# Contiguous loading of the expert matrices with a de-interleaving PSUM copy, bias split moved to GpSimd, and later slots for two front-end steps

A Trainium2 kernel in raw Bass, reviewed for correctness before it was run.

## The reference

~~~python
import numpy as np
import jax
import jax.numpy as jnp
def _softmax(x, axis=-1):
    return jax.nn.softmax(x, axis=axis)
def _gelu(x):
    return jax.nn.gelu(x, approximate=True)
def _silu(x):
    return jax.nn.silu(x)
def _sigmoid(x):
    return jax.nn.sigmoid(x)
def _layernorm(x, axis=-1, eps=1e-05):
    m = jnp.mean(x, axis=axis, keepdims=True)
    v = jnp.var(x, axis=axis, keepdims=True)
    return (x - m) / jnp.sqrt(v + eps)
def _scatter_add(tgt, idx, src, axis=0):
    return tgt.at[idx].add(src)
def _segment_sum(src, seg, n):
    return jax.ops.segment_sum(src, seg, n)
kernel_name = 'mk_adaln_ffn_d1_seqx_r2_bef02c'
def setup_inputs(seed: int=0):
    np.random.seed(seed)
    _w = jnp.asarray
    def _rec_inputs():
        import jax
        import jax.numpy as jnp
        _rk = jax.random.key(seed)
        x = -0.000125 + 0.9999 * jax.random.normal(jax.random.fold_in(_rk, 1), (8, 512, 2048), jnp.float32)
        _lenS = 512 - jax.random.randint(jax.random.fold_in(_rk, 7), (8,), 0, max(1, 512 // 4) + 1, jnp.int32)
        _lenS2 = 512 - jax.random.randint(jax.random.fold_in(_rk, 8), (8,), 0, max(1, 512 // 4) + 1, jnp.int32)
        itok_B_3_7 = jax.random.randint(jax.random.fold_in(_rk, 11), (8,), 3, 8, jnp.int32)
        return (x, itok_B_3_7)
    x, itok_B_3_7 = _rec_inputs()
    def _L0_cond_setup():
        import jax, jax.numpy as jnp
        import numpy as np
        RANK = 16
        ALPHA = 16.0
        SCALING = ALPHA / RANK
        N_ADAPTERS = 8
        IN_F = 2048
        OUT_F = 2048
        BATCH = 4
        SEQ = 1024
        key = jax.random.key(seed)
        kx, ka, kb, ki = jax.random.split(key, 4)
        x = jax.random.normal(kx, (BATCH, SEQ, IN_F), dtype=jnp.float32)
        A = jax.random.normal(ka, (N_ADAPTERS, OUT_F, RANK), dtype=jnp.float32) * 0.02
        B = jax.random.normal(kb, (N_ADAPTERS, RANK, IN_F), dtype=jnp.float32) * 0.02
        adapter_ids = jax.random.randint(ki, (BATCH,), 0, N_ADAPTERS, dtype=jnp.int32)
        return {'x': x, 'A': A, 'B': B, 'adapter_ids': adapter_ids}
    _L0_cond_all = _L0_cond_setup()
    _L0_cond_in = {k: v for k, v in _L0_cond_all.items() if k in ('A', 'B')}
    del _L0_cond_all
    def _L0_ffn_setup():
        import jax, jax.numpy as jnp
        import numpy as np
        TOP_K = 2
        SCALING = 32.0 / 64.0
        key = jax.random.key(seed)
        ks = jax.random.split(key, 6)
        Bsz, S, Din, Dout, R, E = (4, 1024, 2048, 2048, 64, 16)
        x = jax.random.normal(ks[0], (Bsz, S, Din), dtype=jnp.float32)
        base_w = jax.random.normal(ks[1], (Dout, Din), dtype=jnp.float32) * 0.02
        base_b = jax.random.normal(ks[2], (Dout,), dtype=jnp.float32) * 0.02
        A = jax.random.normal(ks[3], (R, Din), dtype=jnp.float32) * (1.0 / np.sqrt(Din))
        B = jax.random.normal(ks[4], (E, Dout, R), dtype=jnp.float32) * 0.02
        router_w = jax.random.normal(ks[5], (E, Din), dtype=jnp.float32) * 0.02
        return {'x': x, 'base_w': base_w, 'base_b': base_b, 'A': A, 'B': B, 'router_w': router_w}
    _L0_ffn_all = _L0_ffn_setup()
    _L0_ffn_in = {k: v for k, v in _L0_ffn_all.items() if k in ('base_w', 'base_b', 'A', 'B', 'router_w')}
    del _L0_ffn_all
    return {'x': x, 'itok_B_3_7': itok_B_3_7, 'L0_cond_A': _L0_cond_in['A'], 'L0_cond_B': _L0_cond_in['B'], 'L0_ffn_base_w': _L0_ffn_in['base_w'], 'L0_ffn_base_b': _L0_ffn_in['base_b'], 'L0_ffn_A': _L0_ffn_in['A'], 'L0_ffn_B': _L0_ffn_in['B'], 'L0_ffn_router_w': _L0_ffn_in['router_w']}
def reference(x, itok_B_3_7, L0_cond_A, L0_cond_B, L0_ffn_base_w, L0_ffn_base_b, L0_ffn_A, L0_ffn_B, L0_ffn_router_w):
    import jax
    import jax.numpy as jnp
    def _L0_cond_ref(x, A, B, adapter_ids):
        import jax, jax.numpy as jnp
        import numpy as np
        RANK = 16
        ALPHA = 16.0
        SCALING = ALPHA / RANK
        N_ADAPTERS = 8
        IN_F = 2048
        OUT_F = 2048
        BATCH = 4
        SEQ = 1024
        B_sel = B[adapter_ids]
        A_sel = A[adapter_ids]
        Bx = jnp.einsum('bni,bri->bnr', x, B_sel)
        out = jnp.einsum('bnr,bor->bno', Bx, A_sel)
        return out * SCALING
    def _L0_ffn_ref(x, base_w, base_b, A, B, router_w):
        import jax, jax.numpy as jnp
        import numpy as np
        TOP_K = 2
        SCALING = 32.0 / 64.0
        base_out = jnp.einsum('bsi,oi->bso', x, base_w) + base_b
        res_hidden = jnp.einsum('bsi,ri->bsr', x, A)
        logits = jnp.einsum('bsi,ei->bse', x, router_w)
        probs = jax.nn.softmax(logits, axis=-1)
        topw, topi = jax.lax.top_k(probs, TOP_K)
        topw = topw / (jnp.sum(topw, axis=-1, keepdims=True) + 1e-06)
        num_experts = B.shape[0]
        combine = jnp.sum(jax.nn.one_hot(topi, num_experts, dtype=x.dtype) * topw[..., None], axis=-2)
        delta = jnp.einsum('bse,bsr,eor->bso', combine, res_hidden, B)
        return base_out + delta * SCALING
    x = x + _L0_ffn_ref(_L0_cond_ref(x, L0_cond_A, L0_cond_B, itok_B_3_7), L0_ffn_base_w, L0_ffn_base_b, L0_ffn_A, L0_ffn_B, L0_ffn_router_w)
    return x
_drawn_inputs = setup_inputs
def setup_inputs(seed=0):
    import zlib
    import numpy as np
    out = dict(_drawn_inputs(seed))
    spreads = {}
    factors = {'L0_ffn_base_b': 2.768, 'L0_ffn_A': 8.0, 'L0_ffn_B': 8.0, 'L0_ffn_router_w': 8.0}
    for name, (base, spread) in spreads.items():
        noise = np.random.default_rng([zlib.crc32(name.encode()), seed]).standard_normal(out[name].shape)
        drawn = base * np.exp(spread * noise) if base else spread * noise
        out[name] = jnp.asarray(drawn.astype(out[name].dtype))
    for name, factor in factors.items():
        out[name] = (out[name] * factor).astype(out[name].dtype)
    return out
~~~

## The kernel before

This version passed the check below.

~~~python
from contextlib import ExitStack
import concourse.bass as bass
from concourse import mybir
F32 = mybir.dt.float32
F32R = mybir.dt.float32r
I32 = mybir.dt.int32
U32 = mybir.dt.uint32
ALU = mybir.AluOpType
ACT = mybir.ActivationFunctionType
AX = mybir.AxisListType
P = 128
BANK = 512
RING = 4
def adaln_ffn(nc, x, itok, cond_A, cond_B, base_w, base_b, ffn_A, ffn_B, router_w, out):
    NB, T, D = x.shape
    NAD, _, RK = cond_A.shape
    E, O, R = ffn_B.shape
    NT = T // P
    NC = D // BANK
    KD = D // P
    KC = KD // NC
    OC = O // BANK
    EH = E // 2
    NP = E // 2
    MT = OC * NT
    assert T == BANK and NB * RK == P and 2 * R == P and EH * RK == P and D == O
    W_GROUPS = O // (NT * P)
    B_GROUPS = 2
    X_GROUP0 = W_GROUPS + B_GROUPS
    TB_S, TB_R, TB = D // P * RK, D // P * RK + 2 * RK, D // P * RK + 3 * RK
    x_v = x.rearrange("b (t p) d -> b p t d", p=P)
    out_v = out.rearrange("b (t p) d -> b p t d", p=P)
    w_v = base_w.rearrange("(g t p) d -> g p t d", t=NT, p=P)
    bexp_v = ffn_B.rearrange("e (c t p) r -> c t p e r", t=NT, p=P)
    condA_v = cond_A.rearrange("n (c p s) k -> n p c (s k)", p=P, s=KC)
    with ExitStack() as ctx:
        def sb(name, shape, dt=F32):
            return ctx.enter_context(nc.sbuf_tensor(name, shape, dt))
        def sem(name):
            return ctx.enter_context(nc.semaphore(name))
        g_dram = nc.dram_tensor("g_hilo", (2, P, O), F32, kind="Internal").ap()
        xbuf = [sb(f"xbuf{q}", [P, NT, D]) for q in range(2)]
        bexpT = sb("bexpT", [P, NP, O])
        h_r = sb("h_r", [P, 2, 2, 2, BANK], F32R)
        u_r = sb("u_r", [P, 2, 2, 2, T], F32R)
        sbx_r = sb("sbx_r", [P, 2, T], F32R)
        gm_r = sb("gm_r", [P, 2, O], F32R)
        xT = sb("xT", [P, RING, T])
        table = sb("table", [P, NB, TB])
        cur = sb("cur", [P, 2, TB])
        tmp = sb("tmp", [P, 2, T])
        bxp = tmp[:, 0, :]
        bx = sb("bx", [P, T])
        ident = sb("ident", [P, P])
        spread = sb("spread", [P, P])
        iota_e = sb("iota_e", [P, E])
        tok = sb("tok", [1, NB], I32)
        mx = sb("mx", [P, NT])
        ex = sb("ex", [P, NT, E])
        ssum = sb("ssum", [P, NT])
        rs = sb("rs", [P, NT])
        top = sb("top", [P, NT, 8])
        sel = xT[:, 0, 0:NT * 2 * E].rearrange("p (t k e) -> p t k e", t=NT, k=2)
        comb = xT[:, 1, 0:NT * E].rearrange("p (t e) -> p t e", t=NT)
        wt2 = xT[:, 1, 128:128 + 2 * NT].rearrange("p (t k) -> p t k", t=NT)
        topf = xT[:, 1, 256:256 + 2 * NT].rearrange("p (t k) -> p t k", t=NT)
        topi = xT[:, 1, 384:384 + 8 * NT].bitcast(U32).rearrange("p (t k) -> p t k", t=NT)
        combk = xT[:, 2:4, :].rearrange("p a (t e k) -> p (a t) e k", e=E, k=RK)
        flat = bexpT[:, :, :].rearrange("p a o -> p (a o)")
        def carve(at, n):
            return flat[:, at:at + n]
        condb_n = carve(0, D)
        ffna_n = carve(D, D)[0:R + E, :]
        conda_n = carve(3 * D, D).rearrange("p (b c s k) -> p b c s k", b=NB, c=NC, s=KC)
        ffnaT = carve(4 * D, KD * (R + E)).rearrange("p (j m) -> p j m", j=KD)
        sum16 = carve(5 * D, RK)
        grT = carve(7 * D, NB * P)[0:E, :].rearrange("e (b g u k) -> e b g u k", b=NB, u=2, k=RK)
        bias_n = carve(6 * D, O)
        a_r = u_r[:, :, :, :, :].rearrange("p q l h t -> p (q l h t)").rearrange("p (l j m) -> p l j m", l=2, j=KD)
        wT_r = h_r[:, :, :, :, :].rearrange("p s l h o -> p (s l h) o").rearrange("p (n l) o -> p n l o", n=RING)
        ps = ctx.enter_context(nc.psum_tensor("ps", [P, 8, BANK], F32))
        XP, HB, ACC, MISC, BXB = 0, 2, 4, 6, 7
        s_const, s_idn, s_sum, s_iota = sem("const"), sem("idn"), sem("sum16"), sem("iota")
        s_tok, s_conda, s_condb, s_small, s_bias = sem("tok"), sem("conda"), sem("condb"), sem("small"), sem("bias")
        s_asked = sem("conda_asked")
        s_load = [[sem(f"load{q}{c}") for c in range(NC)] for q in range(2)]
        s_store = [sem(f"store{c}") for c in range(OC)]
        s_gst, s_gm = sem("g_stored"), [sem("gm0"), sem("gm1")]
        s_biashi, s_biaslo = sem("bias_hi"), sem("bias_lo")
        s_ahi, s_alo = sem("a_hi"), sem("a_lo")
        s_wt, s_whi, s_wlo, s_wmm = sem("w_transposed"), sem("w_hi"), sem("w_lo"), sem("w_used")
        s_ghi, s_glo = sem("g_hi"), sem("g_lo")
        s_st, s_se = sem("small_transposed"), sem("small_copied")
        s_sm, s_grs, s_sel, s_table = sem("ga_gr"), sem("gr_copied"), sem("gr_spread"), sem("table_done")
        s_bt, s_be = sem("b_transposed"), [sem("b_even"), sem("b_odd")]
        s_cur = sem("cur")
        s_xt, s_xe, s_bxq = sem("x_transposed"), sem("xT_copied"), sem("bx_quad")
        s_bxp, s_lg, s_rep, s_bx = sem("bx_partial"), sem("logits"), sem("bx_spread"), sem("bx_copied")
        s_lm, s_exp, s_comb, s_ct = sem("logits_minus_max"), sem("exp"), sem("comb"), sem("comb_transposed")
        s_combk = sem("comb_by_k")
        s_up, s_uhi, s_ulo = sem("u_product"), sem("u_hi"), sem("u_lo")
        s_sbhi, s_sblo = sem("sb_hi"), sem("sb_lo")
        s_h, s_hhi, s_hlo = sem("h_done"), sem("h_hi"), sem("h_lo")
        s_acc, s_out = sem("tile_done"), sem("tile_added")
        s_dve, s_gate = sem("dve_chain"), sem("dve_gate")
        CREDIT = RING
        DVE_PER_FRONT = 17
        def need(eng, s, v):
            if not isinstance(v, int) or v > 0:
                eng.wait_ge(s, v)
        def f32(ap):
            return ap.bitcast(F32)
        class Batch:
            def __init__(self, half, q):
                self.half, self.q, self.n = half, q, half * 2 + q
        def batches(eng, step):
            step(Batch(0, 0), Batch(0, 1))
            with eng.Fori(0, NB // 2 - 1) as i:
                step(Batch(i, 1), Batch(i + 1, 0))
                step(Batch(i + 1, 0), Batch(i + 1, 1))
            step(Batch(NB // 2 - 1, 1), None)
        B_RING = 4 * NC * B_GROUPS // 2
        B_AT = {m: (B_RING + m,) if m < 8 else (B_RING + 2 * m - 8, B_RING + 2 * m - 7) for m in range(12)}
        H_AT = 12
        def b_bank(n):
            return n % RING if n < B_RING else HB + n % 2
        def copy_b(eng, copy, n):
            g, c, s = n // (4 * NC), n // 4 % NC, n % 4
            oc, pair = 2 * g + c // 2, 4 * (c % 2) + s
            eng.wait_ge(s_bt, n + 1)
            copy(bexpT[:, pair, oc * BANK:(oc + 1) * BANK], ps[:, b_bank(n), :]).then_inc(s_be[n % 2], 1)
        T_AT = {m: (2 * m, 2 * m + 1) for m in range(8)}
        Q_AT = {2: 0, 4: 1, 6: 2, 8: 3}
        SPREAD_AT, MAX_AT, EXP_AT, TOP_AT, COMB_AT = 9, 9, 9, 10, 11
        CT_AT = UP_AT = {13: 0, 14: 1}
        LO_AT = {14: 0, 15: 1}
        block = ctx.enter_context(nc.Block())
        @block.sync
        def _(sp):
            def load_w(g, c):
                sp.dma_start(xbuf[g % 2][:, :, c * BANK:(c + 1) * BANK],
                             w_v[g, :, :, c * BANK:(c + 1) * BANK]).then_inc(s_load[g % 2][c], 16)
            def load_b(g, c):
                q, oh, eh = g % 2, c // 2, c % 2
                for t in range(NT):
                    dst = xbuf[q][:, t, c * BANK:(c + 1) * BANK].rearrange("p (e r) -> p e r", r=R)
                    sp.dma_start(dst, bexp_v[2 * (g - W_GROUPS) + oh, t, :, eh * EH:(eh + 1) * EH, :])\
                      .then_inc(s_load[q][c], 16)
            def load_x(b, q, c):
                sp.dma_start(xbuf[q][:, :, c * BANK:(c + 1) * BANK],
                             x_v[b, :, :, c * BANK:(c + 1) * BANK]).then_inc(s_load[q][c], 16)
            sp.dma_start(ffna_n[0:R, :], ffn_A).then_inc(s_small, 16)
            sp.dma_start(ffna_n[R:R + E, :], router_w).then_inc(s_small, 16)
            for row in (64, 96):
                sp.dma_start(bias_n[row:row + 1, :], base_b.rearrange("(a o) -> a o", a=1)).then_inc(s_bias, 16)
            for g in range(2):
                for c in range(NC):
                    if (g, c) == (0, 2):
                        sp.wait_ge(s_asked, 1)
                    load_w(g, c)
            sp.wait_ge(s_biaslo, 1)
            sp.dma_start(f32(gm_r[64:P, 1, :]), f32(gm_r[64:P, 0, :])).then_inc(s_bias, 16)
            def load_gm(b, q):
                for rep in range(2):
                    for l in range(2):
                        row = (2 * rep + l) * RK
                        sp.dma_start(f32(gm_r[row:row + RK, q, :]),
                                     g_dram[l, bass.ds(b * RK, RK), :]).then_inc(s_gm[q], 16)
            for g in range(2, X_GROUP0 + 2):
                if g == X_GROUP0 + 1:
                    sp.wait_ge(s_gst, 16 * (W_GROUPS + 1))
                    load_gm(0, 0)
                for c in range(NC):
                    if g - 2 < W_GROUPS:
                        sp.wait_ge(s_wt, KD * (g - 2) + KC * (c + 1))
                    else:
                        sp.wait_ge(s_bt, 4 * NC * (g - 2 - W_GROUPS) + 4 * (c + 1))
                    if g < W_GROUPS:
                        load_w(g, c)
                    elif g < X_GROUP0:
                        load_b(g, c)
                    else:
                        load_x(g - X_GROUP0, g % 2, c)
                if g - 2 < W_GROUPS:
                    sp.wait_ge(s_glo, g - 2 + 1 + 2)
                    sp.dma_start(g_dram[:, :, (g - 2) * BANK:(g - 1) * BANK].rearrange("l p o -> p l o"),
                                 tmp[:, :, :]).then_inc(s_gst, 16)
            def step(b, f):
                if f is not None:
                    need(sp, s_acc, b.n * MT)
                    load_gm(f.n, f.q)
                for c in range(OC):
                    sp.wait_ge(s_out, b.n * MT + NT * (c + 1))
                    sp.dma_start(out_v[b.n, :, :, c * BANK:(c + 1) * BANK],
                                 xbuf[b.q][:, :, c * BANK:(c + 1) * BANK]).then_inc(s_store[c], 16)
                    if c > 0:
                        reload(b, c - 1)
                reload(b, OC - 1)
            def reload(b, c):
                if isinstance(b.n, int) and b.n + 2 >= NB:
                    return
                sp.wait_ge(s_store[c], b.n * 16 + 16)
                load_x(b.n + 2, b.q, c)
            step(Batch(0, 0), Batch(0, 1))
            with sp.Fori(0, NB // 2 - 2) as i:
                step(Batch(i, 1), Batch(i + 1, 0))
                step(Batch(i + 1, 0), Batch(i + 1, 1))
            h = NB // 2 - 2
            step(Batch(h, 1), Batch(h + 1, 0))
            step(Batch(h + 1, 0), Batch(h + 1, 1))
            step(Batch(h + 1, 1), None)
            for c in range(OC):
                sp.wait_ge(s_store[c], 16 * NB)
        @block.gpsimd
        def _(pool):
            pool.memset(ident[:, :], 0.0).then_inc(s_idn, 1)
            pool.wait_ge(s_idn, 1)
            pool.affine_select(out=ident[:, :], in_=ident[:, :], compare_op=ALU.not_equal, fill=1.0, base=0,
                               pattern=[[-1, P]], channel_multiplier=1).then_inc(s_idn, 1)
            pool.sem_inc(s_wlo, CREDIT)
            pool.sem_inc(s_wmm, CREDIT)
            pool.sem_inc(s_glo, 2)
            pool.sem_inc(s_gst, 16)
            fills = [(f32(gm_r[64:P, 0, :]), 0.0), (grT, 0.0), (table[:, :, :], 0.0), (f32(sbx_r[64:P, :, :]), 1.0)]
            pool.wait_ge(s_idn, 2)
            for n, (where, value) in enumerate(fills):
                pool.memset(where, value).then_inc(s_const, 1)
                pool.wait_ge(s_const, n + 1)
            pool.iota(iota_e[:, :], [[1, E]], base=0, channel_multiplier=0,
                      allow_small_or_imprecise_dtypes=True).then_inc(s_iota, 1)
            pool.wait_ge(s_iota, 1)
            def take(f):
                pool.wait_ge(s_se, 8)
                pool.wait_ge(s_table, 3)
                need(pool, s_h, (f.n - 1) * 2 * OC)
                need(pool, s_lg, f.n - 1)
                pool.tensor_copy(cur[:, f.q, :], table[:, f.n, :]).then_inc(s_cur, 1)
            take(Batch(0, 0))
            def step(b, f):
                if f is not None:
                    take(f)
            batches(pool, step)
        @block.scalar
        def _(act):
            def copy(dst, src):
                return act.activation(dst, src, ACT.Copy)
            def by_chunk(ap):
                return ap.rearrange("p b c s k -> p (c s) b k")
            act.dma_start(tok[:, :], itok.rearrange("(a b) -> a b", a=1)).then_inc(s_tok, 16)
            act.wait_ge(s_tok, 16)
            ids = []
            for b in range(NB):
                ids.append(act.value_load(tok[0:1, b:b + 1], min_val=0, max_val=NAD - 1))
                act.dma_start(conda_n[:, b, :, :, :].rearrange("p c s k -> p c (s k)"),
                              condA_v[ids[b], :, :, :]).then_inc(s_conda, 16)
            act.sem_inc(s_asked, 1)
            for b in range(NB):
                act.dma_start(condb_n[b * RK:(b + 1) * RK, :], cond_B[ids[b], :, :]).then_inc(s_condb, 16)
            act.wait_ge(s_bias, 32)
            act.wait_ge(s_const, 1)
            for row in (64, 96):
                copy(gm_r[row:row + 1, 0, :], bias_n[row:row + 1, :]).then_inc(s_biashi, 1)
            act.wait_ge(s_conda, 16 * NB)
            copy(a_r[:, 0, :, :].rearrange("p j (b k) -> p j b k", b=NB), by_chunk(conda_n)).then_inc(s_ahi, 1)
            with act.Fori(0, W_GROUPS // 2) as i:
                for q in range(2):
                    g = i * 2 + q
                    for j in range(KD):
                        n = g * KD + j
                        act.wait_ge(s_wt, n + 1)
                        act.wait_ge(s_wmm, n - RING + 1 + CREDIT)
                        copy(wT_r[:, j % RING, 0, :], ps[:, j % RING, :]).then_inc(s_whi, 1)
                    act.wait_ge(s_wmm, (g + 1) * KD + CREDIT)
                    act.wait_ge(s_gst, g * 16 + 16)
                    copy(tmp[:, 0, :].bitcast(F32R), ps[:, ACC + q, :]).then_inc(s_ghi, 1)
            for n in range(0, B_RING, 2):
                copy_b(act, copy, n)
            def h_hi(b, c):
                for h in range(2):
                    act.wait_ge(s_h, (b.n * OC + c) * 2 + h + 1)
                    if h == 0:
                        need(act, s_acc, (b.n * OC + c - 1) * NT)
                    copy(h_r[:, c % 2, 0, h, :], ps[:, HB + h, :]).then_inc(s_hhi, 1)
            def slot(f, m):
                for j in T_AT.get(m, ()):
                    n = f.n * KD + j
                    act.wait_ge(s_xt, n + 1)
                    if j % 4 == 0:
                        need(act, s_bxq, f.n * NC + j // 4)
                    if j == 0:
                        need(act, s_ct, f.n * 2)
                    copy(xT[:, j % RING, :], ps[:, XP + j % 2, :]).then_inc(s_xe, 1)
                if m == 8:
                    act.wait_ge(s_bxq, f.n * NC + NC)
                    need(act, s_ulo, f.n * 2)
                    copy(bxp, ps[:, BXB, :]).then_inc(s_bxp, 1)
                if m == EXP_AT:
                    act.wait_ge(s_lm, f.n + 1)
                    act.activation(ex[:, :, :], ex[:, :, :], ACT.Exp).then_inc(s_exp, 1)
                if m == SPREAD_AT:
                    act.wait_ge(s_rep, f.n + 1)
                    need(act, s_up, f.n * 2)
                    copy(bx[:, :], ps[:, BXB, :]).then_inc(s_bx, 1)
                    act.wait_ge(s_bx, f.n + 1)
                    need(act, s_acc, (f.n - 1) * MT)
                    copy(sbx_r[0:64, f.q, :], bx[0:64, :]).then_inc(s_sbhi, 1)
                if m == COMB_AT:
                    act.wait_ge(s_comb, f.n + 1)
                    for a in range(2):
                        copy(combk[:, 2 * a:2 * a + 2].rearrange("p t e k -> p (t e) k"),
                             comb[:, 2 * a:2 * a + 2].rearrange("p t e -> p (t e)").unsqueeze(2)
                             .to_broadcast([P, 2 * E, RK])).then_inc(s_combk, 1)
                if m in UP_AT:
                    h = UP_AT[m]
                    act.wait_ge(s_up, f.n * 2 + h + 1)
                    copy(u_r[:, f.q, 0, h, :], tmp[:, h, :]).then_inc(s_uhi, 1)
            act.wait_ge(s_gst, 16 * (W_GROUPS + 1))
            first = Batch(0, 0)
            for m in range(MT):
                slot(first, m)
                for n in B_AT.get(m, ()):
                    if n % 2 == 0:
                        copy_b(act, copy, n)
                if m == H_AT:
                    h_hi(first, 0)
            def step(b, f):
                for c in range(OC):
                    if c < OC - 1:
                        h_hi(b, c + 1)
                    elif f is not None:
                        h_hi(f, 0)
                    for t in range(NT):
                        if f is not None:
                            slot(f, c * NT + t)
            batches(act, step)
        @block.vector
        def _(dve):
            dve.wait_ge(s_idn, 2)
            dve.tensor_reduce(sum16, ident[:, :].rearrange("p (g u k) -> p u k g", u=2, k=RK)[:, 0], AX.X, ALU.add)\
               .then_inc(s_sum, 1)
            dve.wait_ge(s_sum, 1)
            dve.tensor_copy(spread[:, :].rearrange("p (g k) -> p g k", k=RK),
                            sum16.unsqueeze(1).to_broadcast([P, P // RK, RK])).then_inc(s_sum, 1)
            tb = table[:, :, 0:KD * RK].rearrange("p b (j k) -> p j b k", k=RK)
            def small_copy(n):
                dve.wait_ge(s_st, n + 1)
                bank = ps[:, n % RING, :]
                if n < 4:
                    dst, src = ffnaT[:, 4 * n:4 * n + 4, :], bank.rearrange("p (j m) -> p j m", j=4)[:, :, 0:R + E]
                else:
                    dst, src = tb[:, 4 * (n - 4):4 * (n - 3)], bank.rearrange("p (j b k) -> p j b k", j=4, b=NB)
                dve.tensor_copy(dst, src).then_inc(s_se, 1)
            for n in range(4):
                small_copy(n)
            dve.wait_ge(s_biashi, 2)
            dve.tensor_tensor(gm_r[96:97, 0, :], bias_n[96:97, :], f32(gm_r[96:97, 0, :]), ALU.subtract)\
               .then_inc(s_biaslo, 1)
            dve.wait_ge(s_ahi, 1)
            by_b = a_r[:, :, :, :].rearrange("p l j (b k) -> p l j b k", b=NB)
            dve.tensor_tensor(by_b[:, 1], conda_n.rearrange("p b c s k -> p (c s) b k"), f32(by_b[:, 0]),
                              ALU.subtract).then_inc(s_alo, 1)
            dve.wait_ge(s_const, 4)
            dve.wait_ge(s_sm, 1)
            ga = ps[:, MISC, 0:P].rearrange("p (b k) -> p b k", b=NB)
            for n in range(2):
                dve.tensor_scalar(table[n * R:(n + 1) * R, :, TB_S + n * RK:TB_S + (n + 1) * RK],
                                  ga[0:R], 0.5, None, ALU.mult).then_inc(s_table, 1)
            for g in range(P // (2 * RK)):
                dve.tensor_copy(grT[:, :, g, 0, :], ps[R:R + E, MISC, 0:P].rearrange("p (b k) -> p b k", b=NB))\
                   .then_inc(s_grs, 1)
            with dve.Fori(0, W_GROUPS // 2) as i:
                for q in range(2):
                    g = i * 2 + q
                    for j in range(KD):
                        n = g * KD + j
                        dve.wait_ge(s_whi, n + 1)
                        dve.tensor_tensor(wT_r[:, j % RING, 1, :], ps[:, j % RING, :],
                                          f32(wT_r[:, j % RING, 0, :]), ALU.subtract).then_inc(s_wlo, 1)
                    dve.wait_ge(s_ghi, g + 1)
                    dve.tensor_tensor(tmp[:, 1, :].bitcast(F32R), ps[:, ACC + q, :], tmp[:, 0, :], ALU.subtract)\
                       .then_inc(s_glo, 1)
            for n in range(4, 8):
                small_copy(n)
            dve.wait_ge(s_sel, 1)
            dve.tensor_copy(table[:, :, TB_R:TB_R + E], ps[:, BXB, 0:NB * E].rearrange("p (b e) -> p b e", b=NB))\
               .then_inc(s_table, 1)
            for n in range(1, B_RING, 2):
                copy_b(dve, dve.tensor_copy, n)
            def h_lo(b, c):
                for h in range(2):
                    dve.wait_ge(s_hhi, (b.n * OC + c) * 2 + h + 1)
                    dve.tensor_tensor(h_r[:, c % 2, 1, h, :], ps[:, HB + h, :], f32(h_r[:, c % 2, 0, h, :]),
                                      ALU.subtract).then_inc(s_hlo, 1)
            def slot(f, m):
                base = f.n * DVE_PER_FRONT
                at = {MAX_AT: 0, TOP_AT: 1, COMB_AT: 10}.get(m, 0)
                count = [at]
                def link(ins):
                    count[0] += 1
                    return ins.then_inc(s_dve, 1)
                def after(n=None):
                    dve.wait_ge(s_dve, base + (count[0] if n is None else n))
                def wide(ap):
                    return ap.unsqueeze(2).to_broadcast([P, NT, E])
                if m == MAX_AT:
                    dve.wait_ge(s_lg, f.n + 1)
                    lg = ps[:, MISC, 0:NT * E].rearrange("p (t e) -> p t e", t=NT)
                    link(dve.tensor_reduce(mx[:, :], lg, AX.X, ALU.max))
                    after()
                    dve.tensor_tensor(ex[:, :, :], lg, wide(mx[:, :]), ALU.subtract).then_inc(s_lm, 1)
                if m == TOP_AT:
                    dve.wait_ge(s_exp, f.n + 1)
                    link(dve.tensor_reduce(ssum[:, :], ex[:, :, :], AX.X, ALU.add))
                    after()
                    link(dve.reciprocal(rs[:, :], ssum[:, :]))
                    after()
                    link(dve.tensor_tensor(ex[:, :, :], ex[:, :, :], wide(rs[:, :]), ALU.mult))
                    after()
                    dve.sem_inc(s_gate, 1)
                    for t in range(NT):
                        link(dve.max(top[:, t, :], ex[:, t, :]))
                    after()
                    dve.sem_inc(s_gate, 1)
                    for t in range(NT):
                        ins = dve.max_index(topi[:, t, :], top[:, t, :], ex[:, t, :])
                        if t == NT - 1:
                            link(ins)
                    link(dve.scalar_tensor_tensor(out=rs[:, :], in0=top[:, :, 0], scalar=1e-6, in1=top[:, :, 1],
                                                  op0=ALU.add, op1=ALU.add))
                if m == COMB_AT:
                    after()
                    link(dve.reciprocal(ssum[:, :], rs[:, :]))
                    link(dve.tensor_copy(topf[:, :, :], topi[:, :, 0:2]))
                    after()
                    link(dve.tensor_tensor(wt2[:, :, :], top[:, :, 0:2],
                                           ssum[:, :].unsqueeze(2).to_broadcast([P, NT, 2]), ALU.mult))
                    iota_w = iota_e[:, :].unsqueeze(1).to_broadcast([P, NT, E])
                    for k in range(2):
                        link(dve.tensor_tensor(sel[:, :, k, :], iota_w, wide(topf[:, :, k]), ALU.is_equal))
                    after()
                    for k in range(2):
                        link(dve.tensor_tensor(sel[:, :, k, :], sel[:, :, k, :], wide(wt2[:, :, k]), ALU.mult))
                    after()
                    dve.tensor_tensor(comb[:, :, :], sel[:, :, 0, :], sel[:, :, 1, :], ALU.add).then_inc(s_comb, 1)
                    dve.wait_ge(s_sbhi, f.n + 1)
                    dve.tensor_tensor(sbx_r[32:64, f.q, :], bx[32:64, :], f32(sbx_r[32:64, f.q, :]), ALU.subtract)\
                       .then_inc(s_sblo, 1)
                if m in UP_AT:
                    h = UP_AT[m]
                    dve.wait_ge(s_ct, f.n * 2 + h + 1)
                    need(dve, s_uhi, f.n * 2 - 2 + h + 1)
                    dve.tensor_tensor(tmp[:, h, :], ps[:, (MISC, BXB)[h], :], bx[:, :], ALU.mult).then_inc(s_up, 1)
                if m in LO_AT:
                    for h in (LO_AT[m],):
                        dve.wait_ge(s_uhi, f.n * 2 + h + 1)
                        dve.tensor_tensor(u_r[:, f.q, 1, h, :], tmp[:, h, :], f32(u_r[:, f.q, 0, h, :]),
                                          ALU.subtract).then_inc(s_ulo, 1)
            first = Batch(0, 0)
            for m in range(MT):
                slot(first, m)
                for n in B_AT.get(m, ()):
                    if n % 2 == 1:
                        copy_b(dve, dve.tensor_copy, n)
                if m == H_AT:
                    h_lo(first, 0)
            def step(b, f):
                for c in range(OC):
                    if c < OC - 1:
                        h_lo(b, c + 1)
                    elif f is not None:
                        h_lo(f, 0)
                    for t in range(NT):
                        m = c * NT + t
                        if f is not None and m == MT - 1:
                            slot(f, m)
                        dve.wait_ge(s_acc, b.n * MT + m + 1)
                        xs = xbuf[b.q][:, t, c * BANK:(c + 1) * BANK]
                        dve.tensor_tensor(xs, ps[:, ACC + t % 2, :], xs, ALU.add).then_inc(s_out, 1)
                        if f is not None and m < MT - 1:
                            slot(f, m)
            batches(dve, step)
        @block.tensor
        def _(pe):
            pe.wait_ge(s_idn, 2)
            def flip(bank, at, src, n=P):
                return pe.transpose(ps[:, bank, at:at + n], src, ident[0:n, 0:n])
            def w_transposes(q, j):
                c, s = j // KC, j % KC
                for t in range(NT):
                    src = xbuf[q][:, t, c * BANK:(c + 1) * BANK].rearrange("p (m s) -> p s m", s=KC)[:, s, :]
                    ins = flip(j % RING, t * P, src)
                ins.then_inc(s_wt, 1)
            def w_products(q, g, j):
                n = g * KD + j
                pe.wait_ge(s_wlo, n + 1 + CREDIT)
                if j == 0:
                    pe.wait_ge(s_glo, g - 2 + 1 + 2)
                hi, lo = wT_r[:, j % RING, 0, :], wT_r[:, j % RING, 1, :]
                acc = ps[:, ACC + q, :]
                pe.matmul(acc, a_r[:, 0, j, :], hi, start=(j == 0), stop=False)
                pe.matmul(acc, a_r[:, 0, j, :], lo, start=False, stop=False)
                ins = pe.matmul(acc, a_r[:, 1, j, :], hi, start=False, stop=(j == KD - 1))
                ins.then_inc(s_wmm, 1)
                return ins
            pe.wait_ge(s_small, 32)
            by_s = ffna_n.rearrange("p (c m s) -> p c s m", c=NC, s=KC)
            for n in range(4):
                for j in range(4):
                    ins = flip(n, j * P, by_s[:, n, j, :], R + E)
                ins.then_inc(s_st, 1)
            pe.wait_ge(s_se, 4)
            pe.wait_ge(s_conda, 16 * NB)
            for j in range(KD):
                a_j = conda_n[:, :, j // KC, j % KC, :]
                ins = pe.matmul(ps[0:R + E, MISC, 0:P], ffnaT[:, j, :], a_j, start=(j == 0), stop=(j == KD - 1))
            ins.then_inc(s_sm, 1)
            LEAD = 3
            pe.wait_ge(s_alo, 1)
            with pe.Fori(0, W_GROUPS // 2) as i:
                for q in range(2):
                    g = i * 2 + q
                    for j in range(KD + LEAD):
                        if j < KD:
                            if j % KC == 0:
                                pe.wait_ge(s_load[q][j // KC], i * 16 + 16)
                            pe.wait_ge(s_wlo, g * KD + j - RING + 1 + CREDIT)
                            w_transposes(q, j)
                        if j >= LEAD:
                            w_products(q, g, j - LEAD)
            pe.wait_ge(s_condb, 16 * NB)
            for n in range(4, 8):
                pe.wait_ge(s_wlo, W_GROUPS * KD + CREDIT)
                for j in range(4):
                    jj = 4 * (n - 4) + j
                    ins = flip(n % RING, j * P, condb_n[:, jj * P:(jj + 1) * P])
                ins.then_inc(s_st, 1)
            pe.wait_ge(s_grs, P // (2 * RK))
            for b in range(NB):
                ins = pe.matmul(ps[:, BXB, b * E:(b + 1) * E], grT[:, b].rearrange("e g u k -> e (g u k)"),
                                ident[0:E, 0:E], start=True, stop=True)
            ins.then_inc(s_sel, 1)
            def b_transposes(n):
                g, c, s = n // (4 * NC), n // 4 % NC, n % 4
                if s == 0:
                    pe.wait_ge(s_load[g][c], 16 * (W_GROUPS // 2 + NT))
                need(pe, s_be[n % 2], (n - (RING if n < B_RING else 2)) // 2 + 1)
                for t in range(NT):
                    ins = flip(b_bank(n), t * P, xbuf[g][:, t, c * BANK + s * P:c * BANK + (s + 1) * P])
                ins.then_inc(s_bt, 1)
            pe.wait_ge(s_se, 8)
            for n in range(B_RING):
                b_transposes(n)
            def h_products(b, c):
                pe.wait_ge(s_cur, b.n + 1)
                for h in range(2):
                    need(pe, s_hlo, (b.n * OC + c - 1) * 2 + h + 1)
                    for j in range(4):
                        ins = pe.matmul(ps[32 * j:32 * j + 32, HB + h, :], cur[:, b.q, TB_S:TB_S + 2 * RK],
                                        bexpT[:, 4 * h + j, c * BANK:(c + 1) * BANK], start=True, stop=True)
                    ins.then_inc(s_h, 1)
            def tile_products(b, c, t):
                m = c * NT + t
                acc = ps[:, ACC + t % 2, :]
                if m == 0:
                    pe.wait_ge(s_ulo, b.n * 2 + 2)
                    pe.wait_ge(s_sblo, b.n + 1)
                    pe.wait_ge(s_gm[b.q], b.half * 64 + 64)
                if t == 0:
                    pe.wait_ge(s_hlo, (b.n * OC + c) * 2 + 2)
                need(pe, s_out, b.n * MT + m - 1)
                tok_t = slice(t * P, (t + 1) * P)
                for h in range(2):
                    hi, lo = h_r[:, c % 2, 0, h, :], h_r[:, c % 2, 1, h, :]
                    pe.matmul(acc, u_r[:, b.q, 0, h, tok_t], hi, start=(h == 0), stop=False)
                    pe.matmul(acc, u_r[:, b.q, 0, h, tok_t], lo, start=False, stop=False)
                    pe.matmul(acc, u_r[:, b.q, 1, h, tok_t], hi, start=False, stop=False)
                pe.matmul(acc, sbx_r[:, b.q, tok_t], gm_r[:, b.q, c * BANK:(c + 1) * BANK], start=False, stop=True)\
                  .then_inc(s_acc, 1)
            def slot(f, m):
                if m in Q_AT:
                    c = Q_AT[m]
                    pe.wait_ge(s_xe, f.n * KD + 4 * c + 4)
                    if c == 0:
                        pe.wait_ge(s_cur, f.n + 1)
                        need(pe, s_up, f.n * 2)
                    for j in range(4):
                        jj = 4 * c + j
                        w = cur[:, f.q, jj * RK:(jj + 2) * RK]
                        ins = pe.matmul(ps[32 * j:32 * j + 32, BXB, :], w, xT[:, j, :],
                                        start=(c == 0), stop=(c == NC - 1))
                    ins.then_inc(s_bxq, 1)
                for j in T_AT.get(m, ()):
                    if j % 4 == 0:
                        pe.wait_ge(s_load[f.q][j // 4], load_count(f))
                    need(pe, s_xe, f.n * KD + j - 1)
                    for t in range(NT):
                        ins = flip(XP + j % 2, t * P, xbuf[f.q][:, t, j * P:(j + 1) * P])
                    ins.then_inc(s_xt, 1)
                if m == SPREAD_AT:
                    pe.wait_ge(s_bxp, f.n + 1)
                    for t in range(NT):
                        ins = pe.matmul(ps[:, MISC, t * E:(t + 1) * E], bxp[:, t * P:(t + 1) * P],
                                        cur[:, f.q, TB_R:TB_R + E], start=True, stop=True)
                    ins.then_inc(s_lg, 1)
                    pe.matmul(ps[:, BXB, :], spread[:, :], bxp,
                              start=True, stop=True).then_inc(s_rep, 1)
                if m in CT_AT:
                    h = CT_AT[m]
                    pe.wait_ge(s_combk, f.n * 2 + 2)
                    if h == 1:
                        pe.wait_ge(s_bx, f.n + 1)
                    for t in range(NT):
                        w = combk[:, t, h * EH:(h + 1) * EH, :].rearrange("p e k -> p (e k)")
                        ins = flip((MISC, BXB)[h], t * P, w)
                    ins.then_inc(s_ct, 1)
            def load_count(f):
                return f.half * 16 + 16 * (W_GROUPS // 2 + NT + 1)
            for s in s_be:
                pe.wait_ge(s, B_RING // 2)
            pe.wait_ge(s_glo, W_GROUPS + 2)
            pe.wait_ge(s_sum, 2)
            pe.wait_ge(s_bias, 48)
            first = Batch(0, 0)
            for m in range(MT):
                slot(first, m)
                for n in B_AT.get(m, ()):
                    b_transposes(n)
                if m == H_AT:
                    for s in s_be:
                        pe.wait_ge(s, 2 * NC * B_GROUPS)
                    h_products(first, 0)
            def step(b, f):
                for c in range(OC):
                    if c < OC - 1:
                        h_products(b, c + 1)
                    elif f is not None:
                        h_products(f, 0)
                    for t in range(NT):
                        tile_products(b, c, t)
                        if f is not None:
                            slot(f, c * NT + t)
            batches(pe, step)
_INS = ["x", "itok_B_3_7", "L0_cond_A", "L0_cond_B", "L0_ffn_base_w", "L0_ffn_base_b", "L0_ffn_A", "L0_ffn_B",
        "L0_ffn_router_w"]
def kernel(**inputs):
    import numpy as np
    import concourse.bacc as bacc
    from concourse.bass_utils import run_bass_kernel_spmd
    nc = bacc.Bacc("TRN2", target_bir_lowering=False, num_devices=1)
    arrays, args = {}, []
    for name in _INS:
        a = np.ascontiguousarray(inputs[name])
        arrays[f"in_{name}"] = a
        args.append(nc.dram_tensor(f"in_{name}", a.shape, mybir.dt.from_np(a.dtype), kind="ExternalInput").ap())
    shape = inputs["x"].shape
    args.append(nc.dram_tensor("out_0", shape, F32, kind="ExternalOutput").ap())
    adaln_ffn(nc, *args)
    r = run_bass_kernel_spmd(nc, [arrays], core_ids=[0])
    return r.results[0]["out_0"]
~~~

## The change

Each partition now loads four consecutive rows of `ffn_B` per expert, so a descriptor moves 1 KiB instead of 256 B. The PE transposes 128-column blocks of that layout, and the copy out of PSUM puts experts and output columns back in order inside `bexpT`. The hi/lo split of the bias moves from ScalarE and VectorE to the idle GpSimd queue. The wait for the split adapter moves to the first product, so the first weight transposes start sooner. The expansion of `comb` and the low half of `sbx_r` move one slot later to shorten the front's critical path.

~~~diff
--- before.py
+++ after.py
@@ -30,9 +30,9 @@
     TB_S, TB_R, TB = D // P * RK, D // P * RK + 2 * RK, D // P * RK + 3 * RK
     x_v = x.rearrange("b (t p) d -> b p t d", p=P)
     out_v = out.rearrange("b (t p) d -> b p t d", p=P)
     w_v = base_w.rearrange("(g t p) d -> g p t d", t=NT, p=P)
-    bexp_v = ffn_B.rearrange("e (c t p) r -> c t p e r", t=NT, p=P)
+    bexp_v = ffn_B.rearrange("e (c p t) r -> c p e (t r)", t=NT, p=P)
     condA_v = cond_A.rearrange("n (c p s) k -> n p c (s k)", p=P, s=KC)
     with ExitStack() as ctx:
         def sb(name, shape, dt=F32):
             return ctx.enter_context(nc.sbuf_tensor(name, shape, dt))
@@ -127,12 +127,18 @@
         def copy_b(eng, copy, n):
             g, c, s = n // (4 * NC), n // 4 % NC, n % 4
             oc, pair = 2 * g + c // 2, 4 * (c % 2) + s
             eng.wait_ge(s_bt, n + 1)
-            copy(bexpT[:, pair, oc * BANK:(oc + 1) * BANK], ps[:, b_bank(n), :]).then_inc(s_be[n % 2], 1)
+            bank = ps[:, b_bank(n), :].rearrange("p (e h m) -> p e h m", e=2, h=2)
+            for e in range(2):
+                dst = bexpT[e * R:(e + 1) * R, pair, oc * BANK:(oc + 1) * BANK]\
+                    .rearrange("p (m h l) -> p l h m", h=2, l=2)
+                for l in range(2):
+                    ins = copy(dst[:, l], bank[l * R:(l + 1) * R, e])
+            ins.then_inc(s_be[n % 2], 1)
         T_AT = {m: (2 * m, 2 * m + 1) for m in range(8)}
         Q_AT = {2: 0, 4: 1, 6: 2, 8: 3}
-        SPREAD_AT, MAX_AT, EXP_AT, TOP_AT, COMB_AT = 9, 9, 9, 10, 11
+        SPREAD_AT, MAX_AT, EXP_AT, TOP_AT, COMB_AT, COMBK_AT = 9, 9, 9, 10, 11, 12
         CT_AT = UP_AT = {13: 0, 14: 1}
         LO_AT = {14: 0, 15: 1}
         block = ctx.enter_context(nc.Block())
         @block.sync
@@ -141,12 +147,12 @@
                 sp.dma_start(xbuf[g % 2][:, :, c * BANK:(c + 1) * BANK],
                              w_v[g, :, :, c * BANK:(c + 1) * BANK]).then_inc(s_load[g % 2][c], 16)
             def load_b(g, c):
                 q, oh, eh = g % 2, c // 2, c % 2
-                for t in range(NT):
-                    dst = xbuf[q][:, t, c * BANK:(c + 1) * BANK].rearrange("p (e r) -> p e r", r=R)
-                    sp.dma_start(dst, bexp_v[2 * (g - W_GROUPS) + oh, t, :, eh * EH:(eh + 1) * EH, :])\
-                      .then_inc(s_load[q][c], 16)
+                for s in range(NT):
+                    e = eh * EH + 2 * s
+                    dst = xbuf[q][:, s, c * BANK:(c + 1) * BANK].rearrange("p (e f) -> p e f", e=2)
+                    sp.dma_start(dst, bexp_v[2 * (g - W_GROUPS) + oh, :, e:e + 2, :]).then_inc(s_load[q][c], 16)
             def load_x(b, q, c):
                 sp.dma_start(xbuf[q][:, :, c * BANK:(c + 1) * BANK],
                              x_v[b, :, :, c * BANK:(c + 1) * BANK]).then_inc(s_load[q][c], 16)
             sp.dma_start(ffna_n[0:R, :], ffn_A).then_inc(s_small, 16)
@@ -157,17 +163,18 @@
                 for c in range(NC):
                     if (g, c) == (0, 2):
                         sp.wait_ge(s_asked, 1)
                     load_w(g, c)
-            sp.wait_ge(s_biaslo, 1)
-            sp.dma_start(f32(gm_r[64:P, 1, :]), f32(gm_r[64:P, 0, :])).then_inc(s_bias, 16)
             def load_gm(b, q):
                 for rep in range(2):
                     for l in range(2):
                         row = (2 * rep + l) * RK
                         sp.dma_start(f32(gm_r[row:row + RK, q, :]),
                                      g_dram[l, bass.ds(b * RK, RK), :]).then_inc(s_gm[q], 16)
             for g in range(2, X_GROUP0 + 2):
+                if g == W_GROUPS:
+                    sp.wait_ge(s_biaslo, 1)
+                    sp.dma_start(f32(gm_r[64:P, 1, :]), f32(gm_r[64:P, 0, :])).then_inc(s_bias, 16)
                 if g == X_GROUP0 + 1:
                     sp.wait_ge(s_gst, 16 * (W_GROUPS + 1))
                     load_gm(0, 0)
                 for c in range(NC):
@@ -228,8 +235,14 @@
                 pool.wait_ge(s_const, n + 1)
             pool.iota(iota_e[:, :], [[1, E]], base=0, channel_multiplier=0,
                       allow_small_or_imprecise_dtypes=True).then_inc(s_iota, 1)
             pool.wait_ge(s_iota, 1)
+            pool.wait_ge(s_bias, 32)
+            for n, row in enumerate((64, 96)):
+                pool.tensor_copy(gm_r[row:row + 1, 0, :], bias_n[row:row + 1, :]).then_inc(s_biashi, 1)
+                pool.wait_ge(s_biashi, n + 1)
+            pool.tensor_tensor(gm_r[96:97, 0, :], bias_n[96:97, :], f32(gm_r[96:97, 0, :]), ALU.subtract)\
+                .then_inc(s_biaslo, 1)
             def take(f):
                 pool.wait_ge(s_se, 8)
                 pool.wait_ge(s_table, 3)
                 need(pool, s_h, (f.n - 1) * 2 * OC)
@@ -255,12 +268,8 @@
                               condA_v[ids[b], :, :, :]).then_inc(s_conda, 16)
             act.sem_inc(s_asked, 1)
             for b in range(NB):
                 act.dma_start(condb_n[b * RK:(b + 1) * RK, :], cond_B[ids[b], :, :]).then_inc(s_condb, 16)
-            act.wait_ge(s_bias, 32)
-            act.wait_ge(s_const, 1)
-            for row in (64, 96):
-                copy(gm_r[row:row + 1, 0, :], bias_n[row:row + 1, :]).then_inc(s_biashi, 1)
             act.wait_ge(s_conda, 16 * NB)
             copy(a_r[:, 0, :, :].rearrange("p j (b k) -> p j b k", b=NB), by_chunk(conda_n)).then_inc(s_ahi, 1)
             with act.Fori(0, W_GROUPS // 2) as i:
                 for q in range(2):
@@ -303,9 +312,9 @@
                     copy(bx[:, :], ps[:, BXB, :]).then_inc(s_bx, 1)
                     act.wait_ge(s_bx, f.n + 1)
                     need(act, s_acc, (f.n - 1) * MT)
                     copy(sbx_r[0:64, f.q, :], bx[0:64, :]).then_inc(s_sbhi, 1)
-                if m == COMB_AT:
+                if m == COMBK_AT:
                     act.wait_ge(s_comb, f.n + 1)
                     for a in range(2):
                         copy(combk[:, 2 * a:2 * a + 2].rearrange("p t e k -> p (t e) k"),
                              comb[:, 2 * a:2 * a + 2].rearrange("p t e -> p (t e)").unsqueeze(2)
@@ -351,11 +360,8 @@
                     dst, src = tb[:, 4 * (n - 4):4 * (n - 3)], bank.rearrange("p (j b k) -> p j b k", j=4, b=NB)
                 dve.tensor_copy(dst, src).then_inc(s_se, 1)
             for n in range(4):
                 small_copy(n)
-            dve.wait_ge(s_biashi, 2)
-            dve.tensor_tensor(gm_r[96:97, 0, :], bias_n[96:97, :], f32(gm_r[96:97, 0, :]), ALU.subtract)\
-               .then_inc(s_biaslo, 1)
             dve.wait_ge(s_ahi, 1)
             by_b = a_r[:, :, :, :].rearrange("p l j (b k) -> p l j b k", b=NB)
             dve.tensor_tensor(by_b[:, 1], conda_n.rearrange("p b c s k -> p (c s) b k"), f32(by_b[:, 0]),
                               ALU.subtract).then_inc(s_alo, 1)
@@ -441,8 +447,9 @@
                     for k in range(2):
                         link(dve.tensor_tensor(sel[:, :, k, :], sel[:, :, k, :], wide(wt2[:, :, k]), ALU.mult))
                     after()
                     dve.tensor_tensor(comb[:, :, :], sel[:, :, 0, :], sel[:, :, 1, :], ALU.add).then_inc(s_comb, 1)
+                if m == COMBK_AT:
                     dve.wait_ge(s_sbhi, f.n + 1)
                     dve.tensor_tensor(sbx_r[32:64, f.q, :], bx[32:64, :], f32(sbx_r[32:64, f.q, :]), ALU.subtract)\
                        .then_inc(s_sblo, 1)
                 if m in UP_AT:
@@ -493,8 +500,9 @@
             def w_products(q, g, j):
                 n = g * KD + j
                 pe.wait_ge(s_wlo, n + 1 + CREDIT)
                 if j == 0:
+                    pe.wait_ge(s_alo, 1)
                     pe.wait_ge(s_glo, g - 2 + 1 + 2)
                 hi, lo = wT_r[:, j % RING, 0, :], wT_r[:, j % RING, 1, :]
                 acc = ps[:, ACC + q, :]
                 pe.matmul(acc, a_r[:, 0, j, :], hi, start=(j == 0), stop=False)
@@ -514,9 +522,8 @@
                 a_j = conda_n[:, :, j // KC, j % KC, :]
                 ins = pe.matmul(ps[0:R + E, MISC, 0:P], ffnaT[:, j, :], a_j, start=(j == 0), stop=(j == KD - 1))
             ins.then_inc(s_sm, 1)
             LEAD = 3
-            pe.wait_ge(s_alo, 1)
             with pe.Fori(0, W_GROUPS // 2) as i:
                 for q in range(2):
                     g = i * 2 + q
                     for j in range(KD + LEAD):
@@ -543,10 +550,10 @@
                 g, c, s = n // (4 * NC), n // 4 % NC, n % 4
                 if s == 0:
                     pe.wait_ge(s_load[g][c], 16 * (W_GROUPS // 2 + NT))
                 need(pe, s_be[n % 2], (n - (RING if n < B_RING else 2)) // 2 + 1)
-                for t in range(NT):
-                    ins = flip(b_bank(n), t * P, xbuf[g][:, t, c * BANK + s * P:c * BANK + (s + 1) * P])
+                for u in range(4):
+                    ins = flip(b_bank(n), u * P, xbuf[g][:, s, c * BANK + u * P:c * BANK + (u + 1) * P])
                 ins.then_inc(s_bt, 1)
             pe.wait_ge(s_se, 8)
             for n in range(B_RING):
                 b_transposes(n)
~~~

## The check

The check is the build for the chip, then a run in the instruction-level simulator with its race detector on. The run must end, and the outputs must be finite and agree with the reference within bounds. The ways it can end:

A. it passes
B. a data race: two accesses to the same memory (SBUF, PSUM or DRAM) that nothing orders, a PSUM bank conflict among them
C. a semaphore race: a wait that different increments can meet, or an increment or clear that is not ordered with a wait and can change what the wait sees
D. deadlock or hang: instructions wait on each other for ever, whether the build finds the cycle, the simulator stops, or the run times out
E. NaN or inf turns up in an output or on the way
F. wrong values: finite, but they differ from the reference by more than the check allows
G. a read of memory that was never written or still holds another tile's data, or an access out of bounds
H. the build refuses the kernel: no space, an operand or instruction that the hardware rules do not allow, or a check of the builder such as low-precision accumulation
I. the chip stops the program with an error

## The review, before the run

**Layout of the expert matrices.** The new view has o = 512c + 4p + t, and a partition's 256 floats per expert run as (t r). `flip(b_bank(n), u * P, ...)` takes columns u·128 + l·64 + r. So u = 2e + h and t = 2h + l, and the bank holds partition (l r) and column (e h m) with m = p. The copy sends bank partitions 64l..64l+63, block e, to `bexpT` partitions 64e..64e+63 at column 4m + 2h + l = 4m + t. This is what `h_products` reads. `pair = 4 * (c % 2) + s` matches `e = eh * EH + 2 * s`. Both sides of each copy are [64, 2, 128].

**Partition shifts.** Two of the four copies move data between partitions 0–63 and 64–127. VectorE already does this for `table[n * R:(n + 1) * R]` from `ga[0:R]`. ScalarE has no earlier example here, but the starts are 0 and 64 and there is one input.

**`s_be`.** It still rises once per n, on the last of four copies by one engine. The queue is in order. The old code trusts the same pattern for `max_index`, where only the last of four is linked. Totals stay at 16 per parity, as `2 * NC * B_GROUPS` expects. Bank reuse checks out: n=16 waits for 8 even copies, which includes n=14 in bank 2.

**`s_load`.** There are still four DMAs of 16 per chunk, so 96 = 16·(2+4) holds. Transposes for (c, s) read only chunk c, so the `s_bt` waits before x is loaded still cover it.

**`bias_n` under `bexpT`.** This is the most suspicious place. `bias_n` is pair 6, first overwritten by ScalarE at n=6. Its readers are now on GpSimd. The chain is: GpSimd increments `s_biaslo`; SP waits for it at `g == W_GROUPS`, before any `load_b`; the loads raise `s_load`; PE waits for 96; `s_bt` releases the copy. The order is closed. The other carved tiles (`condb_n`, `ffna_n`, `conda_n`, `ffnaT`, `sum16`, `grT`) keep their old chains through PE or the copying engine.

**`gm_r`.** GpSimd waits on its memset (`s_const`), on `s_bias` 32 and on each `s_biashi` before the next instruction. That covers the lack of order between its cores. SP's copy to slot 1 follows `s_biaslo`, and PE waits for `s_bias` 48. The third increment cannot meet the wait for 32, because it is issued after that wait's consumer.

**Credits.** ScalarE dropped its `s_const` wait and PE its early `s_alo` wait. VectorE still waits for `s_const` 4 before its first `s_wlo` or `s_glo` increment, so GpSimd's credits come first. PE's first `s_wmm` increment needs `s_wlo` 5, hence VectorE. ScalarE's `s_wmm` 1 and `s_gst` 16 can be met only by the credits.

**Early transposes.** The first transposes write banks 0–3, whose small copies are covered by `s_se` 4. `a_r` is read only after `s_alo`. The repeated wait inside the loop is on a semaphore that never falls.

**Slot 12.** VectorE makes `comb` in slot 11, ScalarE expands it in slot 12 after `h_hi(f, 0)`, and PE reads it in slot 13. `h_hi(f, 0)` needs PE's `h_products(f, 0)` and `s_acc` up to 12 tiles, neither of which needs `combk`. No cycle forms. `sbx_r` low still precedes `s_up` in VectorE order, so `bx` is not overwritten early. PE waits on `s_sblo`. The link counts still end at 17.

**SP deadlock.** The moved `s_biaslo` wait depends only on the bias loads, issued first, and on GpSimd fills.

**Least trust.** The GpSimd instructions that write a float32r output, a dtype that engine did not write before, and ScalarE's shifted copies. Both are questions of builder acceptance or rounding. The subtraction's opcode and output dtype otherwise follow the VectorE version.

A 83%, B 5%, C 2%, D 2%, E 0.5%, F 2.5%, G 1%, H 3.5%, I 0.5%

Forecast: A

## The result

The version passed the check.

## Which parts matter

Each of these was run through the same check:

- the change without its part at lines 145 to 162 (from `for t in range(NT):`) of the kernel before: was refused by the build ("IndexError: too many indices for AP: access pattern is 4-dimensional, but 5 were indexed /   line 666, in kernel: adaln_ffn(nc, *args) /   line 144, in adaln_ffn: @block.sync")
- the change without its part at lines 170 to 232 (from `if g == X_GROUP0 + 1:`) of the kernel before: deadlocked ("DeadlockException: Deadlock detected! / simulate(): machine quiescent with 25 timeline(s) still parked — deadlock: /   core 0 I-143: parked on SemWait { wait: SyncWait { sync_type: semaphore, id: 141, ant_name: Some("b_transposed"), wait_mode: sem_ge_imm, wait_value: Some(20), wait_reg: None }, receive_overhead_ns: 0 }")
- the change without its part at lines 259 to 307 (from `act.wait_ge(s_bias, 32)`) of the kernel before: failed with a data race ("RaceCondition: Single-core race (core 0) / WRITE(gm_r) without proper synchronization with prior op WRITE(gm_r) which is Pool instruction #13, but this WRITE is only synchronized with Pool instructions through #8. / Prior Instruction I-406 :  PL TensorCopy wait:S[bias]>=32 out=[dt.float32r@gm_r_set+262144:[[4096, 1], [1, 2048]]] in=[dt.float32@bexpT_set+1060864:[[16384, 1], [1, 2048]]]  update:S[bias_hi]++1")

## Why

The check passed, so the outputs were finite and within bounds and the race detector raised nothing. The line-by-line reasons below come from the code unless a run is named.

**The view and the loader are a pair.** `bexp_v` now has four dimensions, `c p e (t r)`, and `load_b` indexes it with four. With the old loader left in, the build stopped with "too many indices for AP: access pattern is 4-dimensional, but 5 were indexed".

**Layout.** In the new view o = 512c + 4p + t. `flip(b_bank(n), u * P, ...)` takes float f = 128h + 64l + r of expert e, with u = 2e + h, so t = 2h + l. The bank then holds partition 64l + r and column (e h m), with m = p. The copy writes `dst[:, l]` from `bank[l * R:(l + 1) * R, e]`, so the column in `bexpT` is 4m + 2h + l = 4m + t. All four (e, l) blocks are copied. Swapping h and l in the `dst` pattern would exchange columns 4m+1 and 4m+2 with every cell still written, so only the values would show it (not run).

**`bias_n` under `bexpT`.** `bias_n` is `carve(6 * D, O)`, which is pair 6. The left-out run's message confirms the address: the input is bexpT_set+1060864 = 64·16384 + 6·2048. Pair 6 is first overwritten by ScalarE at n=6 (c=1, s=2). Its last reader is now Pool.
- Pool's subtraction raises `s_biaslo`.
- SP waits for it at `if g == W_GROUPS:`, before its first `load_b`.
- PE waits for `s_load` 16·(2+4) = 96, of which 64 come from `load_b`.
- `s_bt` then releases the copy.

Placing that wait at X_GROUP0 instead would leave the n=6 copy unordered with Pool's read (not run).

**One writer for the bias rows.** ScalarE's copies had to go when Pool's came in. With ScalarE's part left as before, the detector reported two unordered writes of `gm_r`: the later write was synchronised with Pool only through #8, while Pool's TensorCopy is #13. The message shown does not name the later writer's engine; that it is ScalarE is read from the code. The wait on `s_const` did not cover the new Pool instructions. Inside Pool, `pool.wait_ge(s_biashi, n + 1)` orders each copy before the next instruction.

**The third `s_bias` increment.** The change deletes SP's early copy of `gm_r[64:P, 0, :]` to slot 1 and adds it back at `if g == W_GROUPS:`. One left-out run had neither this re-insertion nor Pool's split, and it deadlocked. In code order, PE does 16 `b_transposes`, then `pe.wait_ge(s_bias, 48)`, and only then the transposes from n=16 on. SP, in its pass g=7, c=0, waits for `s_bt` 4·4·1 + 4 = 20. `s_bias` gets only 32, so PE stays before the increments SP needs. The message prints only the wait for 20; that PE is parked at 48 is read from the code. It is a missing increment, not a cycle.

**Counts.** `s_be` still rises once per n, on the last of four copies by one engine. n=16 waits for 8 even copies, which includes n=14 in the same bank 2.

**Early weight transposes.** They use banks 0–3, already emptied (`pe.wait_ge(s_se, 4)`). PE reads `a_r` only after `s_alo`, now in `w_products`.

**Slot 12.** ScalarE's expansion waits for `s_comb` from slot 11, and PE waits for `s_combk` in slot 13. VectorE's low half of `sbx_r` still precedes its `s_up` in program order, so `bx` is not rewritten under it.

**Not settled.** No run isolates the copy's index order, the `s_alo` move or slot 12. No timing is shown, so the gain is unknown.

## On a chip

The passing run and the race message show that Pool's float32r write builds and that the simulator runs it, but nothing shown says how the chip's GpSimd rounds to float32r. Nothing shown measures on a chip that the increment on the last of four copies also covers the writes of the three before it. The skill pages say that ScalarE and VectorE queues are strict FIFO and that an increment fires when its own instruction completes. For VectorE they also give a model in which an instruction whose input from PSUM starts in another quadrant than the last one is held until earlier Vector instructions have finished, which fits these four copies; they give no such model for ScalarE.

## The review in hindsight

The forecast was right. The deciding step was to treat `bias_n` under `bexpT` as the most suspicious place and follow the chain from `s_biaslo` through SP, `s_load` and `s_bt` to the copy, because moving the split to Pool moved all its reads of `bias_n` to an engine that does not make the copy. Working out the copy as "column 4m + 2h + l = 4m + t" closed the layout.

The doubt about a float32r output on GpSimd was fair. The left-out run's message shows such a TensorCopy being built.

One inexact line is "ScalarE expands it in slot 12 after `h_hi(f, 0)`". That holds in `step`; in the first front `h_hi(first, 0)` comes after `slot(first, m)` at `H_AT`. Neither order forms a cycle: in `step`, PE's `h_products(f, 0)` does not need `combk`, and in the first front VectorE's slot 11 does not need `h_hi(first, 0)`. The line on the other carved tiles keeping their "old chains" names no wait.

## What to carry to other kernels

When work moves from one engine to another, list what the old engine's waits and increments ordered, overlaid buffers above all, and find the semaphore chain that now orders it. Remove the old writer in the same change: leaving it gave a data race here, because its old wait covered only the new engine's earlier instructions. When a DMA that feeds a counted wait is deleted in one place, check that it returns elsewhere; a missing increment parked engines far from the deletion.
